# A change to a kernel

A Trainium2 kernel in raw Bass. Each change is traced through the code before it is run; then its result is given, and at the end why.

## The inputs

From the reference program:

~~~python
kernel_name = 'mk_gps_d1_gnn_r8_58dd70'
~~~

The reference program's inputs, by name, type and shape:

~~~text
x: float32 [1250, 1024]
src: int32 [40000]
dst: int32 [40000]
edge_weight: float32 [40000]
L0_gnn_W: float32 [1024, 1024]
L0_gnn_b: float32 [1024]
L0_mix_W_qkv: float32 [1024, 3072]
L0_mix_b_qkv: float32 [3072]
L0_mix_W_proj: float32 [1024, 1024]
L0_mix_b_proj: float32 [1024]
L0_ffn_router_weight: float32 [8, 1024]
L0_ffn_ff_pre_act_weight: float32 [8, 512, 1024]
L0_ffn_gate_weight: float32 [8, 512, 1024]
L0_ffn_ff_post_act_weight: float32 [8, 1024, 512]
~~~

## The kernel

This version passes the check below. Parts that the changes do not touch are left out, as marked.

~~~python
from contextlib import ExitStack, contextmanager
import concourse.bass as bass
from concourse import mybir
F32 = mybir.dt.float32
FR = mybir.dt.float32r
BF16 = mybir.dt.bfloat16
I32 = mybir.dt.int32
ALU = mybir.AluOpType
ACT = mybir.ActivationFunctionType
X = mybir.AxisListType.X
T = 1250
TT = 125
NT = T // TT
WIDE = 112
D = 1024
HC = D // 128
SC = 512
NG = 8
HG = 2
PAIRS = 4
KVW = 129
AW = 130
QCUT = [0, 4, 8, 10]
UNITS = 2 * NT + 3 * PAIRS
DEALT = [(1, 0), (1, 2), (1, 4), (1, 6), (2, 0)]
TAIL = [(0, 4), (0, 6), (1, 0), (1, 2), (1, 4)]
NE = 40000
# ... lines 28 to 34 stand in the diff
NCH = -(-((NE + NB * (CHUNK - 1)) // CHUNK) // 8) * 8
NGR = NCH // CG
KP = NCH // 4
START = 28
BW = 132
RB = 4
# ... lines 41 to 47 stand in the diff
FC = DFF // 128
CAP = 391
# ... lines 50 to 52 left out
LNEPS = 1e-05
class Count:
    def __init__(self, engine, sem):
        self.engine, self.sem, self.n = engine, sem, 0
    def then(self, instruction):
        instruction.then_inc(self.sem, 1)
        self.n = self.n + 1
        self.engine.wait_ge(self.sem, self.n)
# ... lines 61 to 64 left out
        before = self.n
# ... lines 66 to 69 left out
class Body:
    def __init__(self, count, base, per):
        self.count, self.base, self.k = count, base, 0
    def then(self, instruction):
        instruction.then_inc(self.count.sem, 1)
        self.k += 1
        self.count.engine.wait_ge(self.count.sem, self.base + self.k)
def build(nc, x, edges_c, w_c, wmain, bqkv, bg, wr_t, wpre, wgate, wpost, out, debug=None):
    with ExitStack() as ctx:
        names = [0]
        def at(off, shape, dt, name):
            t = nc.alloc_sbuf_tensor_at(name, shape, dt, offset=BASE + off)
            size = 4 if dt != BF16 else 2
            for n in shape[1:]:
                size *= n
            assert BASE + off + size <= nc.sbuf_usable_end, (name, BASE + off + size - nc.sbuf_usable_end)
            return t
        def sem(name):
            return ctx.enter_context(nc.semaphore(name))
# ... lines 89 to 91 left out
        A = 0
        SL = A + 81920
        RAW = SL + 32768
        WR = RAW + 16384
        RR = WR + NB * BW * 4 + 16
        RR = -(-RR // 32) * 32
        xt_hi = at(A, [128, NT, HC, 128], FR, "xt_hi")
        xt_lo = at(A + 40960, [128, NT, HC, 128], FR, "xt_lo")
# ... lines 100 to 127 stand in the diff
        sa = at(WR + 34656, [TT, 2, NT, 128], F32, "sa")
        kvblk = at(WR + 44896, [128, PAIRS, AW], F32, "kvblk")
        bkv = at(WR + 46976, [TT, 2, SC], F32, "bkv")
        bq = at(WR + 51072, [128, HG, PAIRS], F32, "bq")
        adj = at(WR, [TT, NB * BW], F32, "adj")
        s1_hi = at(WR, [128, 8, SC], FR, "s1_hi")
        s1_lo = at(WR + 16384, [128, 8, SC], FR, "s1_lo")
# ... lines 135 to 142 left out
        ident = at(take(512), [128, 128], F32, "ident")
        ones = at(take(512), [128, 128], F32, "ones")
        iota = at(take(500), [128, TT], F32, "iota")
# ... lines 146 to 150 left out
        rstd = at(take(8), [TT, 2], F32, "rstd")
        nrm = at(take(160), [TT, 4, NT], F32, "nrm")
        nsc = at(take(80), [TT, 2, NT], F32, "nsc")
        zt = at(take(32), [TT, 2, 2, 2], F32, "zt")
        CST = o
        rec_b = at(take(EC * 16), [TT, EC, 8], BF16, "rec_b")
# ... lines 157 to 160 left out
        tri = at(take(2 * TT), [TT, TT], BF16, "tri")
        last = at(take(4 * TT), [TT, TT], F32, "last")
        iotab = at(take(2 * NB), [TT, NB], BF16, "iotab")
        upto = at(take(8 * NB), [TT, 2, NB], F32, "upto")
        same = at(take(2 * BC * BC), [TT, BC, BC], BF16, "same")
        later = at(take(2 * BC * BC), [TT, BC, BC], BF16, "later")
# ... lines 167 to 224 left out
        rows = at(A + 57856, [CA, 4, D], F32, "rows")
        sg = at(CST, [128, 2, CAPR], F32, "sg")
        gf = at(CST + 3136, [128, 2, CAPR], F32, "gf")
        arow = [at(off, [CA, D], F32, f"arow{a}") for a, off in enumerate((o, A + 74240, WR + 45312, CST + 6272))]
        minus = at(EBO + 512, [128, 2 * NCH], BF16, "minus")
        P = ctx.enter_context(nc.psum_tensor("P", [128, 8, 512], F32))
        offs_d = dram("offs_d", [NCH], I32)
        woff_d = dram("woff_d", [NGR], I32)
        rec_d = dram("rec_d", [128 * NCH, 4])
# ... lines 234 to 240 stand in the diff
        act_step = sem("act_step")
        pool_step = sem("pool_step")
        var_ok = sem("var_ok")
        std_ok = sem("std_ok")
        xn_ok = sem("xn_ok")
        tr_done = sem("tr_done")
        hi_x = sem("hi_x")
        lo_x = sem("lo_x")
        ohb_ok = sem("ohb_ok")
        graph_mm = sem("graph_mm")
        gstep = sem("gstep")
        offs_st = sem("offs_st")
        offs_in = sem("offs_in")
        oh_ok = sem("oh_ok")
        upto_ok = sem("upto_ok")
# ... lines 256 to 258 left out
        raw_in = [sem(f"raw_in{i}") for i in range(4)]
        hi_ok = sem("hi_ok")
# ... lines 261 to 267 stand in the diff
        phik_ok = sem("phik_ok")
        kv_mm = sem("kv_mm")
# ... lines 270 to 273 left out
        at_evac = sem("at_evac")
# ... lines 275 to 282 left out
        rec_w = sem("rec_w")
# ... lines 284 to 337 left out
        x_v = x.rearrange("(i p) d -> p i d", p=TT)
# ... lines 339 to 345 left out
        def in_two(queue, dst, src, done):
            for r in (slice(0, WIDE), slice(WIDE, TT)):
                queue.dma_start(dst[r], src[r]).then_inc(done, 16)
# ... lines 349 to 352 left out
        def tile_of(xt, i, s):
            return xt[:, i, s, 0:TT] if isinstance(i, int) else xt[:, i, s, 0:TT + 1]
        block = ctx.enter_context(nc.Block())
        @block.sync
        def _(sp):
            def load_part(g, p, first=False):
                if not first:
                    sp.wait_ge(lo_ok, g * 8 + 2 * p - 6)
                sp.dma_start(raw[:, 2 * p:2 * p + 2, :], wm_v[:, g, 2 * p:2 * p + 2, :]).then_inc(raw_in[p], 16)
# ... lines 362 to 373 stand in the diff
            sp.wait_ge(offs_st, 32)
            sp.dma_start(woff[:, :], woff_d.rearrange("(o k) -> o k", o=1)).then_inc(offs_in, 16)
            for cg in range(HG):
                for k in range(1, 4):
                    load_group(cg * 3 + k)
                for j in range(PAIRS):
                    sp.wait_ge(at_evac, cg * 20 + 5 * j + 6)
                    sp.dma_start(attn_v[:, :, cg * PAIRS + j, :], sa[:, j % 2, :, :]).then_inc(sa_st[j % 2], 16)
            sp.wait_ge(phiq_ok, 24)
            sp.dma_start(poff[:, :], offs_d.rearrange("(o k) -> o k", o=1)).then_inc(offs_in, 16)
# ... lines 384 to 432 left out
        def _(act):
            in_two(act, ec[:, :, :], edges_c.rearrange("a p c -> p a c"), edges_in)
            in_two(act, wc[:, :], w_c, edges_in)
            def split_hi(g, dst, first=False, slots=range(8)):
                for s in slots:
                    act.wait_ge(raw_in[s // 2], g * 16 + 16)
# ... lines 439 to 468 stand in the diff
                    act.activation(e_b[0:TT, i % 2, :], t_b[0:TT, i % 2, :], ACT.Exp).then_inc(act_step, 1)
                    act.activation(t_b[0:TT, i % 2, :], t_b[0:TT, i % 2, :], ACT.Relu).then_inc(er, 1)
                    if i == NT - 2:
                        split_hi(cg * 3 + 1, s0_hi)
                split_hi(cg * 3 + 2, s0_hi)
# ... lines 474 to 478 left out
                for q in range(3 * PAIRS):
# ... lines 480 to 482 left out
                    act.wait_ge(proj, cg * UNITS + (2 * NT + q + 1))
                    if q >= 2:
                        act.wait_ge(phiq_ok, cg * 12 + (q - 1))
                    act.activation(e_b[:, q % 2, 0:m * TT].rearrange("p (i t) -> p i t", i=m),
                                   P[:, q % 4, 0:m * (TT + 1)].rearrange("p (i t) -> p i t", i=m)[:, :, 0:TT],
                                   ACT.Exp, bias=bq[:, cg, j:j + 1]).then_inc(act_step, 1)
                    act.activation(t_b[:, q % 2, 0:m * TT].rearrange("p (i t) -> p i t", i=m),
                                   P[:, q % 4, 0:m * (TT + 1)].rearrange("p (i t) -> p i t", i=m)[:, :, 0:TT],
                                   ACT.Relu, bias=bq[:, cg, j:j + 1]).then_inc(q_evac, 1)
            def weighted(k):
                act.wait_ge(ohd_ok, k + 1)
                for c in range(CG // 2):
                    act.activation(mvt[:, k % 2, c, 0:TT + 1], ohd[:, k % 2, c, 0:TT + 1], ACT.Copy,
                                   scale=rl_b[:, k * CG + c, 0:2].bitcast(F32)).then_inc(mva_ok, 1)
            def cleared(k):
                act.wait_ge(adj_sum, k + 3)
                act.copy(P[:, 4 + 2 * (k % 2):6 + 2 * (k % 2), 0:2 * BW],
                         blank_w[:, None, :].broadcast_to([128, 2, 2 * BW])).then_inc(zero_ok, 1)
            def y_high(i):
                act.wait_ge(y_in[i // YB], 32)
                act.copy(y_hi[:, i, 0:SC], yraw[:, i % YB, :]).then_inc(yh_ok, 1)
            def adj_hi(i, j):
                act.activation(w_hi[:, j, :], adj[:, bass.ds(i * (NT * BW) + j * BW, TT)], ACT.Copy,
                               scale=nsc[:, 0, j:j + 1]).then_inc(wh_ok, 1)
            act.wait_ge(phiq_ok, 24)
            for n in range(2 * NT):
# ... lines 509 to 518 left out
                act.wait_ge(proj, HG * UNITS + n + 1)
# ... lines 520 to 523 left out
                else:
                    act.copy(y_hi[:, n - NT, SC:], P[0:TT, n % 4, :]).then_inc(yh_ok, 1)
                    y_high(n - NT)
                if n == 2 * NT - 2:
                    act.wait_ge(ch_mm, NGR)
                    act.activation(rstd[:, 0:1], ones[0:TT, 0:1], ACT.Sqrt).then_inc(act_step, 1)
                    act.wait_ge(nrm_ok, 1)
                    act.activation(nrm[:, :, :], nrm[:, :, :], ACT.Sqrt).then_inc(nrm_sq, 1)
# ... lines 532 to 543 left out
            def root(i):
                act.wait_ge(var2, i + 1)
                act.activation(rstd[:, 0:1], rstd[:, 1:2], ACT.Sqrt).then_inc(std2, 1)
# ... lines 547 to 587 left out
            with act.Fori(0, NX - 1) as e:
                swiglu(e)
                for u in range(8):
                    ex_split_hi(e + 1, (u,))
                    a = 2 * (u % 4)
                    split_moe(e + 1, u // 4, (s0_hi, s1_hi)[u // 4], (a, a + 1))
                act.wait_ge(sg_ok, e * FC + FC)
                split_moe(e + 1, 2, s2_hi)
            swiglu(NX - 1)
        @block.gpsimd
# ... lines 598 to 605 stand in the diff
                                    pattern=[[-1, 128]], channel_multiplier=1).then_inc(const_ok, 1)
            nc.gpsimd.iota(iota[:, :], [[1, TT]], base=0, channel_multiplier=0,
                           allow_small_or_imprecise_dtypes=True).then_inc(const_ok, 1)
            nc.gpsimd.iota(pcol[:, :], [[0, 1]], base=1, channel_multiplier=1,
                           allow_small_or_imprecise_dtypes=True).then_inc(const_ok, 1)
            nc.gpsimd.iota(iotak[:, :], [[1, 4]], base=0, channel_multiplier=4,
                           allow_small_or_imprecise_dtypes=True).then_inc(const_ok, 1)
            nc.gpsimd.affine_select(out=trif[:, :], in_=ones[0:TT, 0:TT], compare_op=ALU.is_ge, fill=0.0, base=0,
                                    pattern=[[1, TT]], channel_multiplier=-1).then_inc(const_ok, 1)
            nc.gpsimd.affine_select(out=last[:, :], in_=ones[0:TT, 0:TT], compare_op=ALU.is_ge, fill=0.0, base=1 - TT,
                                    pattern=[[0, TT]], channel_multiplier=1).then_inc(const_ok, 1)
            nc.gpsimd.affine_select(out=laterf[:, :, :], in_=ones[0:TT, 0:BC * BC].rearrange("p (a b) -> p a b", a=BC),
                                    compare_op=ALU.is_ge, fill=0.0, base=0,
                                    pattern=[[-1, BC], [1, BC]], channel_multiplier=0).then_inc(const_ok, 1)
            nc.gpsimd.affine_select(out=lower[:, :], in_=ones[0:TT, 0:TT], compare_op=ALU.is_ge, fill=0.0, base=-1,
                                    pattern=[[-1, TT]], channel_multiplier=1).then_inc(const_ok, 1)
            o80 = ones[0:80, 0:80].rearrange("p (a b) -> p a b", a=8)
            steps.then(nc.gpsimd.affine_select(out=mask80[:, :, :], in_=o80, compare_op=ALU.is_ge, fill=0.0, base=0,
                                               pattern=[[-10, 8], [0, 10]], channel_multiplier=1))
            nc.gpsimd.affine_select(out=mask80[:, :, :], in_=mask80[:, :, :], compare_op=ALU.is_ge, fill=0.0, base=9,
                                    pattern=[[10, 8], [0, 10]], channel_multiplier=-1).then_inc(const_ok, 1)
            pool.wait_ge(const_ok, CONST)
            rz = rec_d.rearrange("(p k) f -> p (k f)", p=128).rearrange("p (r n) -> p r n", r=4)
# ... lines 629 to 641 stand in the diff
                pool.wait_ge(place_ok, b + 1)
                for k in range(b * BC, (b + 1) * BC):
                    pool.indirect_dma_start(out=rec_d, out_offset=bass.IndirectOffsetOnAxis(ap=place_e[:, k:k + 1], axis=0),
                                            in_=rec_b[:, k, :].bitcast(F32), in_offset=None, bounds_check=128 * NCH - 1,
                                            oob_is_err=True).then_inc(scat[b % 2], 16)
            for c in range(2):
                pool.wait_ge(scat[c], 16 * BC * NBLK // 2)
# ... lines 649 to 665 left out
            nc.gpsimd.memset(vo[:, :, :].bitcast(F32), 0.0).then_inc(const_ok, 1)
            nc.gpsimd.iota(io8[:, :], [[1, NX]], base=-NX, channel_multiplier=0,
                           allow_small_or_imprecise_dtypes=True).then_inc(const_ok, 1)
            nc.gpsimd.iota(token[:, 0, :, :], [[0, 2], [0, NT]], base=0, channel_multiplier=1,
                           allow_small_or_imprecise_dtypes=True).then_inc(const_ok, 1)
            nc.gpsimd.iota(token[:, 1, :, :], [[0, 2], [1, NT]], base=1, channel_multiplier=0,
                           allow_small_or_imprecise_dtypes=True).then_inc(const_ok, 1)
# ... lines 673 to 702 left out
        def _(dve):
            v = nc.vector
            steps = Count(dve, dve_step)
# ... lines 706 to 724 stand in the diff
                v.tensor_tensor(bkt_oh[:, b % 2, :, :], iotab[:, None, :].broadcast_to([TT, BC, NB]),
                                bkt[:, cols, None].broadcast_to([TT, BC, NB]), ALU.is_equal).then_inc(oh_ok, 1)
            def places(b):
                cols = slice(b * BC, (b + 1) * BC)
                dve.wait_ge(pre_mm, b + 1)
                v.tensor_copy(upto[:, b % 2, :], P[0:TT, 6 + b % 2, 0:NB]).then_inc(upto_ok, 1)
                if b + 1 < NBLK:
                    one_hot(b + 1)
                steps.then(v.tensor_tensor(same[:, :, :], bkt[:, cols, None].broadcast_to([TT, BC, BC]),
                                           bkt[:, None, cols].broadcast_to([TT, BC, BC]), ALU.is_equal))
                dve.wait_ge(upto_ok, b + 2)
                v.tensor_tensor(picked[:, :, :], bkt_oh[:, b % 2, :, :], upto[:, b % 2, None, :].broadcast_to([TT, BC, NB]), ALU.mult)
                steps.then(v.tensor_tensor(same[:, :, :], same[:, :, :], later[:, :, :], ALU.mult))
                v.tensor_reduce(pk[:, 0, :], picked[:, :, :], X, ALU.add)
                steps.then(v.tensor_reduce(ahead[:, :], same[:, :, :], X, ALU.add))
                steps.then(v.tensor_tensor(pk[:, 0, :], pk[:, 0, :], ahead[:, :], ALU.subtract))
                steps.then(v.tensor_scalar(pk[:, 1, :], pk[:, 0, :], 1.0 / CHUNK, -0.498, ALU.mult, ALU.add))
                steps.then(v.tensor_scalar(pk[:, 1, :], pk[:, 1, :], MAGIC, MAGIC, ALU.add, ALU.subtract))
                steps.then(v.scalar_tensor_tensor(out=pk[:, 0, :], in0=pk[:, 1, :], scalar=-float(CHUNK), in1=pk[:, 0, :],
                                                  op0=ALU.mult, op1=ALU.add))
                v.scalar_tensor_tensor(out=place_e[:, cols], in0=pk[:, 0, :], scalar=float(NCH), in1=pk[:, 1, :],
                                       op0=ALU.mult, op1=ALU.add).then_inc(place_ok, 1)
            def split_lo(g, hi, lo, slots=range(8)):
                for s in slots:
                    dve.wait_ge(hi_ok, g * 8 + (s + 1))
                    v.tensor_tensor(lo[:, s, :], raw[:, s, :], hi[:, s, :].bitcast(F32), ALU.subtract).then_inc(lo_ok, 1)
            def moments(st, src, var):
                for h in range(2):
                    ins = v.bn_stats(stats[:, h, :], src[:, h * SC:(h + 1) * SC])
                st.then(ins)
                v.memset(rstd[:, 0:1], 0.0)
                st.then(v.bn_aggr(mv[:, :], stats[:, :, :]))
                v.tensor_scalar(rstd[:, 1:2], mv[:, 1:2], LNEPS, None, ALU.add).then_inc(var, 1)
            def scaled(st, src, dst, std, n):
# ... lines 759 to 811 stand in the diff
                    dve.wait_ge(at_mm, cg * 20 + (u + 1))
                    pv = P[0:TT, 4 + u % 2, 0:2 * AW].rearrange("p (t c) -> p t c", t=2)
                    z = zt[:, u % 2, :, :]
                    st.then(v.tensor_scalar(z, pv[:, :, 128:130], 1e-6, None, ALU.add))
                    st.then(v.reciprocal(z, z))
                    if gg == 0 and (cg or j >= 2):
                        dve.wait_ge(sa_st[j % 2], cg * 32 + 16 * (j // 2))
                    for t in range(2):
                        ins = v.tensor_tensor(sa[:, j % 2, 2 * gg + t, :].rearrange("p (h m) -> p h m", h=2),
                                              pv[:, t, 0:128].rearrange("p (h m) -> p h m", h=2),
# ... lines 822 to 833 stand in the diff
                    v.tensor_tensor(t_b[0:TT, i % 2, :], P[0:TT, i % 4, :], bkv[:, 0, :], ALU.add).then_inc(kv_evac, 1)
                    if i >= 1:
                        dve.wait_ge(er, cg * NT + i)
                        v.scalar_tensor_tensor(out=phik[:, i - 1, :], in0=e_b[0:TT, (i - 1) % 2, :], scalar=1.0,
# ... lines 838 to 844 stand in the diff
                        dve.wait_ge(kv_mm, cg * NT + (i - 1))
                    v.tensor_tensor(vt[:, i % 2, :, 0:128], P[0:TT, (NT + i) % 4, :].rearrange("p (j c) -> p j c", j=PAIRS),
# ... lines 847 to 850 left out
                                               in1=t_b[0:TT, (NT - 1) % 2, :], op0=ALU.min, op1=ALU.add).then_inc(phik_ok, 1)
                    if i == NT - 2:
# ... lines 853 to 858 stand in the diff
                        src = P[r, 4 + h, 0:2 * KVW].rearrange("p (j c) -> p j c", j=2)
                        v.tensor_copy(kvblk[r, 2 * h:2 * h + 2, 64 * a:64 * a + 64], src[:, :, 64 * a:64 * a + 64]).then_inc(kvblk_ok, 1)
                        v.tensor_copy(kvblk[r, 2 * h:2 * h + 2, 128 + a:129 + a], src[:, :, 128:129]).then_inc(kvblk_ok, 1)
                for q in range(3 * PAIRS):
                    j, a = q // 3, QCUT[q % 3] * TT
                    n = QCUT[q % 3 + 1] * TT - a
                    if q == 3 * PAIRS - 1:
                        split_lo(cg * 3 + 3, s0_hi, s0_lo, range(0, 4))
                    dve.wait_ge(q_evac, cg * 12 + (q + 1))
                    if q % 3 == 0 and j >= 2:
                        dve.wait_ge(at_mm, cg * 20 + 5 * (j - 1))
                    ins = v.scalar_tensor_tensor(out=phiq[:, j % 2, a:a + n], in0=e_b[:, q % 2, 0:n], scalar=1.0,
                                                 in1=t_b[:, q % 2, 0:n], op0=ALU.min, op1=ALU.add)
                    ins.then_inc(phiq_ok, 1)
                    if q % 3 == 0 and j >= 1:
                        attention(cg, j - 1, st)
                    places_at(cg * UNITS + 2 * NT + q)
                    if cg == HG - 1 and q in (4, 5, 7, 8):
                        k = (4, 5, 7, 8).index(q)
                        v.memset(adj[:, k * ZEROS // 4:(k + 1) * ZEROS // 4], 0.0)
                split_lo(cg * 3 + 3, s0_hi, s0_lo, range(4, 8))
                attention(cg, PAIRS - 1, st)
            v.tensor_scalar(iota[:, :], iota[:, :], 1.0, None, ALU.add).then_inc(adj_sum, 1)
# ... lines 882 to 889 left out
            def one_hot(k, a, oh, done):
                v.tensor_tensor(oh[:, k % 2, :, 0:TT], iota[:, None, :].broadcast_to([128, CG, TT]),
                                rl_b[:, k * CG:(k + 1) * CG, a:a + 1].broadcast_to([128, CG, TT]),
                                ALU.is_equal).then_inc(done, 1)
            def y_low(i, h):
                dve.wait_ge(yh_ok, 2 * i + (2 - h))
                cols = slice(h * SC, (h + 1) * SC)
                if h:
                    v.tensor_tensor(y_lo[:, i, cols], P[0:TT, (NT + i) % 4, :], y_hi[:, i, cols].bitcast(F32), ALU.subtract).then_inc(g_evac, 1)
                else:
                    v.tensor_tensor(y_lo[:, i, cols], yraw[:, i % YB, :], y_hi[:, i, cols].bitcast(F32), ALU.subtract).then_inc(yl_ok, 1)
# ... lines 901 to 904 left out
            for n in range(2 * NT):
                for j in range(8):
                    for k in groups_at(n, j):
                        if k % RB == 0:
                            dve.reg_load(window, woff[0:1, k:k + RB])
                            first = [nc.snap(r, min_val=0, max_val=(NB - CG) * BW) for r in window]
# ... lines 911 to 915 left out
                        v.tensor_tensor(blocks, blocks, P[0:TT, 4 + 2 * (k % 2):6 + 2 * (k % 2), 0:2 * BW], ALU.add).then_inc(adj_sum, 1)
# ... lines 917 to 936 left out
            v.reciprocal(nsc[:, :, :], nsc[:, :, :]).then_inc(nsc_ok, 1)
            dve.wait_ge(nsc_ok, 1)
            def adj_lo(i):
                for j in range(NT):
                    dve.wait_ge(wh_ok, i * NT + (j + 1))
                    v.scalar_tensor_tensor(out=w_lo[:, j, :], in0=adj[:, bass.ds(i * (NT * BW) + j * BW, TT)],
                                           scalar=nsc[:, 0, j:j + 1], in1=w_hi[:, j, :].bitcast(F32),
                                           op0=ALU.mult, op1=ALU.subtract).then_inc(wl_ok, 1)
# ... lines 945 to 948 left out
            def residual(i, c, n_res, st):
# ... lines 950 to 957 left out
                scaled(st, xt2[:, c, :], at2[:, c, :], std2, n_res).then_inc(h2_ok, 1)
# ... lines 959 to 965 left out
            def ex_split_lo(e1, chunks=range(HC)):
                for h in chunks:
                    dve.wait_ge(exh, e1 * 8 + (h + 1))
                    v.tensor_tensor(ex_lo[:, h, :], P[:, h % 2, 0:CAPR], ex_hi[:, h, :].bitcast(F32), ALU.subtract).then_inc(exl, 1)
            def moe_lo(e, k, hi, lo, slots=range(8)):
                for q in slots:
                    dve.wait_ge(hi_ok, e * 24 + (MOE + 8 * k + q + 1))
                    v.tensor_tensor(lo[:, q, :], raw[:, q, :], hi[:, q, :].bitcast(F32), ALU.subtract).then_inc(lo_ok, 1)
# ... lines 974 to 982 left out
            v.tensor_tensor(s["pr"][:, :, :], s["lg"][:, :, :], per_token(s["m1"]), ALU.subtract).then_inc(dmax_ok, 1)
# ... lines 984 to 987 left out
            dve.wait_ge(const_ok, CONST + 2)
# ... lines 989 to 1018 left out
            v.tensor_tensor(vo[:, 0:NT, RW - NX:], s["v"][:, :, :], vo[:, 0:NT, 0:NX].bitcast(F32), ALU.subtract).then_inc(vo_ok, 1)
# ... lines 1020 to 1062 left out
            for r in range(2 * NT):
                ranked(r)
                for a, b in SEATS:
                    if r == 2 * b - 1:
                        dve.wait_ge(row_ok, r + 1)
                        if a == 0:
                            dve.wait_ge(const_ok, CONST + 4)
# ... lines 1070 to 1074 left out
            v.tensor_scalar(of_p[:, 0, :].bitcast(I32), found[:, 1, :], 0.0, None, ALU.max).then_inc(place_in, 1)
            steps.then(v.tensor_scalar(found[:, 2, :], found[:, 0, :], 0.0, 200000.0, ALU.is_lt, ALU.mult))
            v.tensor_tensor(of_p[:, 1, :].bitcast(I32), found[:, 1, :], found[:, 2, :], ALU.add).then_inc(place_in, 1)
# ... lines 1078 to 1094 left out
            def swiglu(e, st):
                for m in range(FC):
# ... lines 1097 to 1099 left out
                    v.tensor_tensor(g_lo[:, m, :], gf[:, m % 2, :], g_hi[:, m, :].bitcast(F32), ALU.subtract).then_inc(gl_ok, 1)
# ... lines 1101 to 1110 left out
            with dve.Fori(0, NX - 1) as e:
                swiglu(e, None)
                for u in range(9):
                    if u < 8:
                        ex_split_lo(e + 1, (u,))
                        hi, lo = ((s0_hi, s0_lo), (s1_hi, s1_lo))[u // 4]
# ... lines 1117 to 1124 left out
        def _(pe):
            mm = nc.tensor.matmul
            def three(out, lh, ll, rh, rl_, first, last):
                mm(out, lh, rh, start=first, stop=False)
# ... lines 1129 to 1140 stand in the diff
                         oh_s[:, 8 * k:8 * k + 8, :].rearrange("p a b -> p (a b)"), start=(k == 0), stop=(k == EC // 8 - 1))
            ins.then_inc(graph_mm, 1)
            def prefix(b):
                out = P[0:TT, 6 + b % 2, 0:NB]
                pe.wait_ge(oh_ok, b + 1)
                for c in range(BC):
# ... lines 1147 to 1166 stand in the diff
                        pe.wait_ge(lo_ok, g * 8 + (s + 1))
                    ins = three(out, tile_of(xt_hi, i, s), tile_of(xt_lo, i, s),
                                s0_hi[:, s, :], s0_lo[:, s, :], s == 0, s == 7)
# ... lines 1170 to 1174 left out
            def kv_tile(cg, i):
                pe.wait_ge(kv_evac, cg * 20 + (NT + i + 1))
                pe.wait_ge(phik_ok, cg * NT + (i + 1))
                if i == 0:
                    pe.wait_ge(at_evac, cg * 20 + 1)
# ... lines 1180 to 1186 left out
            def attend(cg, j, units=range(5)):
# ... lines 1188 to 1190 left out
                for gg in units:
                    u = 5 * j + gg
                    if u >= 2:
                        pe.wait_ge(at_evac, cg * 20 + u)
                    for t in range(2):
                        i = 2 * gg + t
                        ins = mm(P[0:TT, 4 + u % 2, t * AW:(t + 1) * AW], phiq[:, j % 2, i * TT:(i + 1) * TT],
                                 kvblk[:, j, :], start=True, stop=True)
                    ins.then_inc(at_mm, 1)
            for cg in range(HG):
                for i in range(NT):
                    if i >= 4:
                        pe.wait_ge(kv_evac, cg * 20 + (i - 3))
# ... lines 1204 to 1209 stand in the diff
                    if i == NT - 1:
                        pe.wait_ge(proj, cg * UNITS + (i + 1))
                        pe.nop().then_inc(w_used, 1)
                for i in range(NT):
                    pe.wait_ge(kv_evac, cg * 20 + (NT + i - 3))
                    def between(s, i=i, cg=cg):
                        prefix_at(cg * UNITS + NT + i, s)
                    ins = row_tile(P[0:TT, (NT + i) % 4, :], i, cg * 3 + 1, i == 0, i == NT - 1, between)
                    ins.then_inc(proj, 1)
                    if i == NT - 1:
                        pe.wait_ge(proj, cg * UNITS + (NT + i + 1))
# ... lines 1221 to 1224 left out
                for q in range(3 * PAIRS):
# ... lines 1226 to 1242 left out
                    if q == 3 * PAIRS - 1:
                        pe.wait_ge(proj, cg * UNITS + UNITS)
# ... lines 1245 to 1247 left out
            def chunk_group(k, spot):
# ... lines 1249 to 1263 left out
                for c in range(CG):
                    if c < CG // 2:
                        pe.wait_ge(mva_ok, k * CG // 2 + c + 1)
# ... lines 1267 to 1271 left out
            def spots_of(k):
                if k == 0:
                    pe.wait_ge(offs_in, 32)
# ... lines 1275 to 1277 left out
            for n in range(2 * NT):
# ... lines 1279 to 1289 left out
                if i == NT - 1:
                    pe.wait_ge(proj, HG * UNITS + n + 1)
# ... lines 1292 to 1441 left out
~~~

## The check

Each version is built for the chip and then run in the instruction-level simulator with its race detector on. The run must end, and the outputs must be finite and agree with the reference within bounds. A version can fail by a data race, a semaphore race, a deadlock, NaN or inf, wrong values, a read of memory that it has not written, or a refusal by the build. The simulator fills memory that was never written with NaN and refuses most reads of bytes that still belong to an earlier tile.

## Change 1, to the kernel above

~~~diff
--- before.py
+++ after.py
@@ -28,7 +28,7 @@
 EC = NE // TT
 BC = 10
 NBLK = EC // BC
-HEADB = 4
+STATS = [(0, 2), (2, 3), (3, 5), (5, 7), (7, 9), (9, 10)]
 NB = NT * NT
 CHUNK = 128
 CG = 4
@@ -41,7 +41,7 @@
 ZEROS = 46 * BW
 YB = 8
 MAGIC = 1.5 * 2.0**23
-CONST = 12
+CONST = 11
 NX = 8
 SEATS = [(0, 8), (8, NT)]
 DFF = 512
@@ -100,28 +100,32 @@
         s0_hi = at(SL, [128, 8, SC], FR, "s0_hi")
         s0_lo = at(SL + 16384, [128, 8, SC], FR, "s0_lo")
         raw = at(RAW, [128, 8, SC], F32, "raw")
-        xin = at(WR, [TT, 2, D], F32, "xin")
-        ec = at(WR + 8192, [TT, 2, EC], I32, "ec")
-        wc = at(WR + 10752, [TT, EC], F32, "wc")
-        tc = at(WR + 12032, [TT, 2, EC], F32, "tc")
-        oh_d = at(WR + 14592, [TT, EC, NT], BF16, "oh_d")
-        oh_s = at(WR + 20992, [TT, EC, NT], BF16, "oh_s")
-        hq = at(WR + 27392, [80, 8, NT], F32, "hq")
-        mask80 = at(WR + 27712, [80, 8, NT], F32, "mask80")
-        hs = at(WR + 28032, [80, NT], F32, "hs")
-        sel80 = at(WR + 28096, [80, NT], F32, "sel80")
-        hsel = at(WR + 28160, [80, NT, NT], F32, "hsel")
-        nch = at(WR + 28576, [TT, NB], F32, "nch")
-        incl = at(WR + 29088, [TT, NB], F32, "incl")
-        base = at(WR + 29600, [TT, NB], F32, "base")
-        iotak = at(WR + 30112, [KP, 4], F32, "iotak")
-        ge = at(WR + 30144, [KP, 4, NB], F32, "ge")
-        offk = at(WR + 31744, [KP, 4], I32, "offk")
-        low_b = at(WR + 32704, [KP, 1], F32, "low_b")
-        slot = at(WR + 32736, [KP, 2, 4], F32, "slot")
-        woffk = at(WR + 32768, [KP, 1], I32, "woffk")
-        trif = at(WR + 31776, [TT, TT], F32, "trif")
-        laterf = at(WR + 32288, [TT, BC, BC], F32, "laterf")
+        xin = at(A + 40960, [TT, NT, D], F32, "xin")
+        ec = at(WR, [TT, 2, EC], I32, "ec")
+        wc = at(WR + 2560, [TT, EC], F32, "wc")
+        tc = at(WR + 3840, [TT, 2, EC], F32, "tc")
+        oh_d = at(WR + 6400, [TT, EC, NT], BF16, "oh_d")
+        oh_s = at(WR + 12800, [TT, EC, NT], BF16, "oh_s")
+        hq = at(WR + 24640, [80, 8, NT], F32, "hq")
+        mask80 = at(WR + 24960, [80, 8, NT], F32, "mask80")
+        hs = at(WR + 25280, [80, NT], F32, "hs")
+        sel80 = at(WR + 25344, [80, NT], F32, "sel80")
+        hsel = at(WR + 25408, [80, NT, NT], F32, "hsel")
+        nch = at(WR + 25824, [TT, NB], F32, "nch")
+        incl = at(WR + 26336, [TT, NB], F32, "incl")
+        base = at(WR + 26848, [TT, NB], F32, "base")
+        iotak = at(WR + 27360, [KP, 4], F32, "iotak")
+        ge = at(WR + 27392, [KP, 4, NB], F32, "ge")
+        offk = at(WR + 28992, [KP, 4], I32, "offk")
+        low_b = at(WR + 29952, [KP, 1], F32, "low_b")
+        slot = at(WR + 29984, [KP, 2, 4], F32, "slot")
+        woffk = at(WR + 30016, [KP, 1], I32, "woffk")
+        trif = at(WR + 29024, [TT, TT], F32, "trif")
+        laterf = at(WR + 29536, [TT, BC, BC], F32, "laterf")
+        statx = at(WR + 30048, [TT, NT, 2, 6], F32, "statx")
+        mvx = at(WR + 30528, [TT, NT, 2], F32, "mvx")
+        rsx = at(WR + 30624, [TT, NT], F32, "rsx")
+        nbx = at(WR + 30688, [TT, NT], F32, "nbx")
         phik = at(WR, [TT, NT, SC], F32, "phik")
         vt = at(WR + 20480, [TT, 2, PAIRS, KVW], F32, "vt")
         phiq = at(WR + 24640, [128, 2, T], F32, "phiq")
@@ -234,7 +238,7 @@
         attn_d = dram("attn_d", [T, D])
         y_d = dram("y_d", [T, D])
         h2_d = dram("h2_d", [T, D])
-        x_in = [sem(f"x_in{i}") for i in range(2)]
+        x_in = [sem(f"x_in{i}") for i in range(NT)]
         edges_in = sem("edges_in")
         const_ok = sem("const_ok")
         dve_step = sem("dve_step")
@@ -261,7 +265,7 @@
         lo_ok = sem("lo_ok")
         w_used = sem("w_used")
         bias_in = sem("bias_in")
-        bias_free = sem("bias_free")
+        nb_ok = sem("nb_ok")
         proj = sem("proj")
         kv_evac = sem("kv_evac")
         er = sem("er")
@@ -362,12 +366,11 @@
             def load_group(g, first=False):
                 for p in range(4):
                     load_part(g, p, first)
-            for c in range(2):
-                in_two(sp, xin[:, c, :], x_v[:, c, :], x_in[c])
+            for i in range(3):
+                in_two(sp, xin[:, i, :], x_v[:, i, :], x_in[i])
             load_group(0, first=True)
-            for i in range(2, NT):
-                sp.wait_ge(tr_done, i - 1)
-                in_two(sp, xin[:, i % 2, :], x_v[:, i, :], x_in[i % 2])
+            for i in range(3, NT):
+                in_two(sp, xin[:, i, :], x_v[:, i, :], x_in[i])
             sp.wait_ge(gstep, 2)
             sp.dma_start(offs_d.rearrange("(p k) -> p k", p=KP), offk[:, :]).then_inc(offs_st, 16)
             sp.dma_start(woff_d.rearrange("(p k) -> p k", p=KP), woffk[:, :]).then_inc(offs_st, 16)
@@ -439,30 +442,42 @@
                     if not first:
                         act.wait_ge(w_used, g * 8 + (s - 7))
                     act.copy(dst[:, s, :], raw[:, s, :]).then_inc(hi_ok, 1)
-            split_hi(0, s0_hi, first=True)
-            def norm_root(i):
-                act.wait_ge(var_ok, i + 1)
-                act.activation(rstd[:, 0:1], rstd[:, 1:2], ACT.Sqrt).then_inc(std_ok, 1)
-            def norm_hi(c, i):
+            def norm_root(b):
+                lo, hi = STATS[b]
+                act.wait_ge(var_ok, b + 1)
+                act.activation(rsx[:, lo:hi], mvx[:, lo:hi, 1], ACT.Sqrt).then_inc(std_ok, 1)
+            def norm_rows(b):
+                act.wait_ge(nb_ok, b + 1)
+                for i in range(*STATS[b]):
+                    act.activation(xin[:, i, :], xin[:, i, :], ACT.Identity, scale=rsx[:, i:i + 1], bias=nbx[:, i:i + 1]).then_inc(xn_ok, 1)
+            def norm_hi(i):
                 act.wait_ge(tr_done, i + 1)
                 act.copy(xt_hi[:, i, :, 0:TT].rearrange("p (b h) t -> p b h t", b=2),
-                         P[:, 2 * c:2 * c + 2, 0:500].rearrange("p b (h t) -> p b h t", h=4)).then_inc(hi_x, 1)
-            norm_root(0)
-            for i in range(1, NT):
-                norm_root(i)
-                norm_hi((i - 1) % 2, i - 1)
-            norm_hi(1, NT - 1)
+                         P[:, 4:6, 0:500].rearrange("p b (h t) -> p b h t", h=4)).then_inc(hi_x, 1)
             def bias_rows(cg):
                 for k in range(2):
                     act.dma_start(bkv[:, k, :], bqkv[cg * SC + (k + 1) * D:cg * SC + (k + 1) * D + SC].partition_broadcast(TT)).then_inc(bias_in, 16)
-            act.wait_ge(bias_free, 1)
             bias_rows(0)
             act.dma_start(bq[:, :, :], bqkv[0:D].rearrange("(g j p) -> p g j", p=128, g=HG),
                           allow_slow_non_contiguous=True).then_inc(bias_in, 16)
+            norm_root(0)
+            norm_rows(0)
+            norm_hi(0)
+            split_hi(0, s0_hi, first=True)
+            norm_root(1)
+            norm_rows(1)
             for cg in range(HG):
                 if cg == 0:
                     act.wait_ge(rec_zero, 32)
                 for i in range(NT):
+                    if cg == 0 and i + 1 < NT:
+                        norm_hi(i + 1)
+                        b = i // 2 + 2
+                        if b < len(STATS):
+                            if i % 2 == 0:
+                                norm_root(b)
+                            else:
+                                norm_rows(b)
                     act.wait_ge(kv_evac, cg * 20 + (i + 1))
                     if i >= 2:
                         act.wait_ge(phik_ok, cg * NT + (i - 1))
@@ -598,8 +613,7 @@
         def _(pool):
             steps = Count(pool, pool_step)
             nc.gpsimd.memset(minus[:, :], -1.0).then_inc(const_ok, 1)
-            for xt in (xt_hi, xt_lo):
-                nc.gpsimd.memset(xt[:, :, :, TT:TT + 1].bitcast(F32), 0.0).then_inc(const_ok, 1)
+            nc.gpsimd.memset(xt_hi[:, :, :, TT:TT + 1].bitcast(F32), 0.0).then_inc(const_ok, 1)
             steps.then(nc.gpsimd.memset(ident[:, :], 0.0))
             steps.then(nc.gpsimd.memset(ones[:, :], 1.0))
             nc.gpsimd.affine_select(out=ident[:, :], in_=ident[:, :], compare_op=ALU.not_equal, fill=1.0, base=0,
@@ -629,13 +643,6 @@
             for c in range(2):
                 pool.dma_start(rz[:, 2 * c:2 * c + 2, :],
                                minus[:, :].bitcast(F32)[:, None, :].broadcast_to([128, 2, NCH])).then_inc(rec_zero, 16)
-            pool.wait_ge(edges_in, 64)
-            nc.gpsimd.tensor_copy(rec_b[:, :, 0:2].bitcast(F32), wc[:, :, None])
-            nc.gpsimd.memset(rec_b[:, :, 7:8], 0.0)
-            steps.then(nc.gpsimd.tensor_copy(rec_b[:, :, 2], wc[:, :]))
-            steps.then(nc.gpsimd.tensor_tensor(wc[:, :], wc[:, :], rec_b[:, :, 2], ALU.subtract))
-            steps.then(nc.gpsimd.tensor_copy(rec_b[:, :, 3], wc[:, :]))
-            nc.gpsimd.tensor_tensor(rec_b[:, :, 4], wc[:, :], rec_b[:, :, 3], ALU.subtract).then_inc(rec_w, 1)
             pool.wait_ge(rec_w, 1)
             pool.wait_ge(rec_zero, 32)
             for b in range(NBLK):
@@ -706,19 +713,49 @@
             def floor_div(dst, src, by, add=0.0):
                 steps.then(v.tensor_scalar(dst, src, 1.0 / by, add / by - 0.498, ALU.mult, ALU.add))
                 steps.then(v.tensor_scalar(dst, dst, MAGIC, MAGIC, ALU.add, ALU.subtract))
+            v.memset(vt[:, :, :, 128:129], 1.0).then_inc(at_evac, 1)
+            v.memset(kvblk[:, :, :], 0.0)
+            steps.then(v.memset(zt[:, :, :, :], 0.0))
+            dve.wait_ge(const_ok, CONST)
+            v.tensor_copy(iotab[:, :], iota[0:TT, 0:NB])
+            v.tensor_copy(tri[:, :], trif[:, :])
+            v.tensor_copy(later[:, :, :], laterf[:, :, :])
+            steps.then(v.tensor_reduce(sel80[:, :], ident[0:80, 0:80].rearrange("p (a b) -> p b a", a=8), X, ALU.add))
+            def row_stats(b):
+                lo, hi = STATS[b]
+                for i in range(lo, hi):
+                    dve.wait_ge(x_in[i], 32)
+                    for h in range(2):
+                        ins = v.bn_stats(statx[:, i, h, :], xin[:, i, h * SC:(h + 1) * SC])
+                steps.then(ins)
+                for i in range(lo, hi):
+                    ins = v.bn_aggr(mvx[:, i, :], statx[:, i, :, :])
+                steps.then(ins)
+                v.tensor_scalar(mvx[:, lo:hi, 1], mvx[:, lo:hi, 1], LNEPS, None, ALU.add).then_inc(var_ok, 1)
+            def row_scales(b):
+                lo, hi = STATS[b]
+                dve.wait_ge(std_ok, b + 1)
+                steps.then(v.reciprocal(rsx[:, lo:hi], rsx[:, lo:hi]))
+                v.scalar_tensor_tensor(out=nbx[:, lo:hi], in0=mvx[:, lo:hi, 0], scalar=-1.0, in1=rsx[:, lo:hi],
+                                       op0=ALU.mult, op1=ALU.mult).then_inc(nb_ok, 1)
+            def norm_lo(i):
+                dve.wait_ge(hi_x, i + 1)
+                v.tensor_tensor(xt_lo[:, i, :, 0:TT].rearrange("p (b h) t -> p b h t", b=2),
+                                P[:, 4:6, 0:500].rearrange("p b (h t) -> p b h t", h=4),
+                                xt_hi[:, i, :, 0:TT].bitcast(F32).rearrange("p (b h) t -> p b h t", b=2),
+                                ALU.subtract)
+                v.memset(xt_lo[:, i, :, TT:TT + 1].bitcast(F32), 0.0).then_inc(lo_x, 1)
+            row_stats(0)
+            row_scales(0)
             dve.wait_ge(edges_in, 64)
             for a in range(2):
                 floor_div(tc[:, a, :], ec[:, a, :], TT)
                 v.scalar_tensor_tensor(out=rec_b[:, :, 6 - a], in0=tc[:, a, :], scalar=-float(TT), in1=ec[:, a, :],
                                        op0=ALU.mult, op1=ALU.add)
             v.scalar_tensor_tensor(out=bkt[:, :], in0=tc[:, 1, :], scalar=float(NT), in1=tc[:, 0, :], op0=ALU.mult, op1=ALU.add)
-            dve.wait_ge(const_ok, CONST)
             for a, o10 in ((0, oh_s), (1, oh_d)):
                 v.tensor_tensor(o10[:, :, :], iota[0:TT, None, 0:NT].broadcast_to([TT, EC, NT]),
                                 tc[:, a, :, None].broadcast_to([TT, EC, NT]), ALU.is_equal).then_inc(ohb_ok, 1)
-            v.tensor_copy(iotab[:, :], iota[0:TT, 0:NB])
-            v.tensor_copy(tri[:, :], trif[:, :])
-            steps.then(v.tensor_copy(later[:, :, :], laterf[:, :, :]))
             v.tensor_scalar(rec_b[:, :, 5:7], rec_b[:, :, 5:7], 1.0, None, ALU.add)
             def one_hot(b):
                 cols = slice(b * BC, (b + 1) * BC)
@@ -759,53 +796,37 @@
                 dve.wait_ge(std, n)
                 st.then(v.reciprocal(rstd[:, 0:1], rstd[:, 0:1]))
                 return v.tensor_scalar(dst, src, mv[:, 0:1], rstd[:, 0:1], ALU.subtract, ALU.mult)
-            def norm_lo(c, i):
-                dve.wait_ge(hi_x, i + 1)
-                v.tensor_tensor(xt_lo[:, i, :, 0:TT].rearrange("p (b h) t -> p b h t", b=2),
-                                P[:, 2 * c:2 * c + 2, 0:500].rearrange("p b (h t) -> p b h t", h=4),
-                                xt_hi[:, i, :, 0:TT].bitcast(F32).rearrange("p (b h) t -> p b h t", b=2),
-                                ALU.subtract).then_inc(lo_x, 1)
-            def norm_tile(st, c, i, arrived):
-                dve.wait_ge(x_in[c], arrived)
-                moments(st, xin[:, c, :], var_ok)
-                scaled(st, xin[:, c, :], xin[:, c, :], std_ok, i + 1).then_inc(xn_ok, 1)
-                norm_lo(1 - c, i - 1)
-            dve.wait_ge(x_in[0], 32)
-            moments(steps, xin[:, 0, :], var_ok)
-            scaled(steps, xin[:, 0, :], xin[:, 0, :], std_ok, 1).then_inc(xn_ok, 1)
+            v.memset(rec_b[:, :, 7:8], 0.0)
+            v.tensor_copy(rec_b[:, :, 0:2].bitcast(F32), wc[:, :, None])
+            steps.then(v.tensor_copy(rec_b[:, :, 2], wc[:, :]))
+            steps.then(v.tensor_tensor(wc[:, :], wc[:, :], rec_b[:, :, 2], ALU.subtract))
+            steps.then(v.tensor_copy(rec_b[:, :, 3], wc[:, :]))
+            v.tensor_tensor(rec_b[:, :, 4], wc[:, :], rec_b[:, :, 3], ALU.subtract).then_inc(rec_w, 1)
             dve.wait_ge(graph_mm, 1)
-            v.tensor_reduce(sel80[:, :], ident[0:80, 0:80].rearrange("p (a b) -> p b a", a=8), X, ALU.add)
             steps.then(v.tensor_tensor(hq[:, :, :], P[0:80, 7, 0:80].rearrange("p (a b) -> p a b", a=8), mask80[:, :, :], ALU.mult))
             steps.then(v.tensor_reduce(hs[:, :], hq[:, :, :].rearrange("p a b -> p b a"), X, ALU.add))
             v.tensor_tensor(hsel[:, :, :], sel80[:, :, None].broadcast_to([80, NT, NT]),
                             hs[:, None, :].broadcast_to([80, NT, NT]), ALU.mult).then_inc(gstep, 1)
-            for i in range(1, NT):
-                norm_tile(steps, i % 2, i, 32 * (i // 2 + 1))
-                if i == 1:
-                    dve.wait_ge(graph_mm, 2)
-                    steps.then(v.tensor_scalar(nch[:, :], P[0:TT, 7, 128:128 + NB], 1.0, None, ALU.max))
-                    floor_div(nch[:, :], nch[:, :], CHUNK, CHUNK - 1.0)
-                    steps.then(v.tensor_tensor_scan(incl[:, :], nch[:, :], nch[:, :], 0.0, ALU.add, ALU.max))
-                    steps.then(v.tensor_tensor(nch[:, :], incl[:, :], nch[:, :], ALU.subtract))
-                    v.tensor_scalar(base[:, :], nch[:, :], float(CHUNK), None, ALU.mult).then_inc(upto_ok, 1)
-                    one_hot(0)
-                    steps.then(v.tensor_tensor(ge[:, :, :], iotak[:, :, None].broadcast_to([KP, 4, NB]),
-                                               incl[0:KP, None, :].broadcast_to([KP, 4, NB]), ALU.is_ge))
-                    steps.then(v.tensor_reduce(iotak[:, :], ge[:, :, :], X, ALU.add))
-                    steps.then(v.tensor_scalar(low_b[:, :], iotak[:, 0:1], float(NB - CG), None, ALU.min))
-                    steps.then(v.tensor_scalar(slot[:, 0, :], iotak[:, :], float(NB - 1), low_b[:, 0:1], ALU.min, ALU.subtract))
-                    steps.then(v.tensor_scalar(slot[:, 1, :], slot[:, 0, :], 2.0, float(512 - 2 * BW), ALU.is_ge, ALU.mult))
-                    v.scalar_tensor_tensor(out=offk[:, :], in0=slot[:, 0, :], scalar=float(BW), in1=slot[:, 1, :], op0=ALU.mult, op1=ALU.add)
-                    v.tensor_scalar(woffk[:, :], low_b[:, :], float(BW), None, ALU.mult).then_inc(gstep, 1)
-                if i >= 3 and i % 2:
-                    places((i - 3) // 2)
-            norm_lo(1, NT - 1)
+            row_stats(1)
+            dve.wait_ge(graph_mm, 2)
+            steps.then(v.tensor_scalar(nch[:, :], P[0:TT, 7, 128:128 + NB], 1.0, None, ALU.max))
+            floor_div(nch[:, :], nch[:, :], CHUNK, CHUNK - 1.0)
+            steps.then(v.tensor_tensor_scan(incl[:, :], nch[:, :], nch[:, :], 0.0, ALU.add, ALU.max))
+            steps.then(v.tensor_tensor(nch[:, :], incl[:, :], nch[:, :], ALU.subtract))
+            v.tensor_scalar(base[:, :], nch[:, :], float(CHUNK), None, ALU.mult).then_inc(upto_ok, 1)
+            one_hot(0)
+            steps.then(v.tensor_tensor(ge[:, :, :], iotak[:, :, None].broadcast_to([KP, 4, NB]),
+                                       incl[0:KP, None, :].broadcast_to([KP, 4, NB]), ALU.is_ge))
+            steps.then(v.tensor_reduce(iotak[:, :], ge[:, :, :], X, ALU.add))
+            places(0)
+            steps.then(v.tensor_scalar(low_b[:, :], iotak[:, 0:1], float(NB - CG), None, ALU.min))
+            steps.then(v.tensor_scalar(slot[:, 0, :], iotak[:, :], float(NB - 1), low_b[:, 0:1], ALU.min, ALU.subtract))
+            steps.then(v.tensor_scalar(slot[:, 1, :], slot[:, 0, :], 2.0, float(512 - 2 * BW), ALU.is_ge, ALU.mult))
+            v.scalar_tensor_tensor(out=offk[:, :], in0=slot[:, 0, :], scalar=float(BW), in1=slot[:, 1, :], op0=ALU.mult, op1=ALU.add)
+            v.tensor_scalar(woffk[:, :], low_b[:, :], float(BW), None, ALU.mult).then_inc(gstep, 1)
+            row_scales(1)
+            norm_lo(0)
             split_lo(0, s0_hi, s0_lo)
-            dve.wait_ge(offs_in, 16)
-            dve.wait_ge(rec_w, 1)
-            v.memset(vt[:, :, :, 128:129], 1.0).then_inc(at_evac, 1)
-            v.memset(kvblk[:, :, :], 0.0).then_inc(bias_free, 1)
-            v.memset(zt[:, :, :, :], 0.0).then_inc(gstep, 1)
             def attention(cg, j, st):
                 for gg in range(5):
                     u = 5 * j + gg
@@ -822,12 +843,20 @@
                                               z[:, t, :, None].broadcast_to([TT, 2, 64]), ALU.mult)
                     ins.then_inc(at_evac, 1)
             def places_at(u):
-                if u % 2 == 0 and HEADB + u // 2 < NBLK:
-                    places(HEADB + u // 2)
+                if u % 2 and (u + 1) // 2 < NBLK:
+                    places((u + 1) // 2)
             for cg in range(HG):
                 st = steps
                 dve.wait_ge(bias_in, 48 + 32 * cg)
                 for i in range(NT):
+                    if cg == 0 and i + 1 < NT:
+                        b = i // 2 + 2
+                        if i % 2 and b < len(STATS):
+                            row_scales(b)
+                        norm_lo(i + 1)
+                        if i % 2 == 0 and b < len(STATS):
+                            row_stats(b)
+                    places_at(cg * UNITS + i)
                     dve.wait_ge(proj, cg * UNITS + (i + 1))
                     if i >= 2:
                         dve.wait_ge(phik_ok, cg * NT + (i - 1))
@@ -838,7 +867,6 @@
                                                in1=t_b[0:TT, (i - 1) % 2, :], op0=ALU.min, op1=ALU.add).then_inc(phik_ok, 1)
                     if i == NT - 2:
                         split_lo(cg * 3 + 1, s0_hi, s0_lo)
-                    places_at(cg * UNITS + i)
                 for i in range(NT):
                     dve.wait_ge(proj, cg * UNITS + (NT + i + 1))
                     if i >= 2:
@@ -853,6 +881,8 @@
                         split_lo(cg * 3 + 2, s0_hi, s0_lo)
                     places_at(cg * UNITS + NT + i)
                 dve.wait_ge(kv_mm, cg * NT + NT)
+                if cg == 0:
+                    dve.wait_ge(offs_in, 16)
                 for h in range(2):
                     for a in range(2):
                         r = slice(64 * a, 64 * a + 64)
@@ -1129,12 +1159,15 @@
                 mm(out, lh, rl_, start=False, stop=False)
                 return mm(out, ll, rh, start=False, stop=last)
             pe.wait_ge(const_ok, CONST)
-            def norm_transposes(c, i):
+            def norm_transposes(i):
                 pe.wait_ge(xn_ok, i + 1)
+                if i:
+                    pe.wait_ge(lo_x, i)
                 for h in range(HC):
-                    ins = nc.tensor.transpose(P[:, 2 * c + h // 4, (h % 4) * TT:(h % 4 + 1) * TT],
-                                              xin[:, c, h * 128:(h + 1) * 128], ident[0:TT, 0:TT])
+                    ins = nc.tensor.transpose(P[:, 4 + h // 4, (h % 4) * TT:(h % 4 + 1) * TT],
+                                              xin[:, i, h * 128:(h + 1) * 128], ident[0:TT, 0:TT])
                 ins.then_inc(tr_done, 1)
+            norm_transposes(0)
             pe.wait_ge(ohb_ok, 2)
             for k in range(EC // 8):
                 ins = mm(P[0:80, 7, 0:80], oh_d[:, 8 * k:8 * k + 8, :].rearrange("p a b -> p (a b)"),
@@ -1147,20 +1180,14 @@
                     mm(out, tri[:, :], bkt_oh[:, b % 2, c, :], start=(c == 0), stop=False)
                 pe.wait_ge(upto_ok, b + 1)
                 mm(out, last[:, :], upto[:, (b - 1) % 2, :] if b else base[:, :], start=False, stop=True).then_inc(pre_mm, 1)
-            norm_transposes(0, 0)
             pe.wait_ge(gstep, 1)
             mm(P[0:TT, 7, 128:128 + NB], ones[0:80, 0:TT], hsel[:, :, :].rearrange("p a b -> p (a b)"),
                start=True, stop=True).then_inc(graph_mm, 1)
-            for i in range(1, NT):
-                if i >= 2:
-                    pe.wait_ge(lo_x, i - 1)
-                norm_transposes(i % 2, i)
-                if i == 2 or (i >= 3 and i % 2):
-                    prefix((i - 1) // 2)
-            pe.wait_ge(lo_x, NT)
+            prefix(0)
+            pe.wait_ge(lo_x, 1)
             def prefix_at(u, s):
-                if u % 2 == 0 and s == 3 and u and HEADB + u // 2 < NBLK:
-                    prefix(HEADB + u // 2)
+                if u % 2 == 0 and s == 4 and u // 2 + 1 < NBLK:
+                    prefix(u // 2 + 1)
             def row_tile(out, i, g, first, last, between=None):
                 for s in range(8):
                     if first:
@@ -1204,6 +1231,8 @@
                     def between(s, i=i, cg=cg):
                         if cg:
                             last_pair(cg - 1, i, s)
+                        if cg == 0 and s == 0 and i + 1 < NT:
+                            norm_transposes(i + 1)
                         prefix_at(cg * UNITS + i, s)
                     ins = row_tile(P[0:TT, i % 4, :], i, cg * 3, i == 0, i == NT - 1, between)
                     ins.then_inc(proj, 1)
~~~

### Trace

1. The hunks, in diff order.
- Constants: `HEADB` goes, `STATS` (six batches over ten tiles) comes, and `CONST` goes 12→11.
- SBUF: `xin` becomes [TT,10,D] on `xt_lo`'s bytes. The setup buffers shift within WR, and `statx`, `mvx`, `rsx`, `nbx` are new.
- Semaphores: `x_in` is per tile; `bias_free` is replaced by `nb_ok`.
- SP: all x loads are issued with no reuse wait.
- ACT: normalization is batched and interleaved into the K loop, and the bias DMAs come earlier.
- Pool: the `xt_lo` memset and the weight splitting are removed.
- DVE: memsets and constant copies are hoisted; `row_stats` and `row_scales` are new and `norm_lo` is rewritten; `rec_w` moves here; `places_at` is re-indexed; the `offs_in` wait moves.
- PE: transposes use banks 4 and 5 and run from `between`; prefixes are re-indexed.

2. `const_ok` count. Pool now increments for minus, xt_hi, ident, iota, pcol, iotak, trif, last, laterf, lower and mask80, which is 11. This equals `CONST`. The later waits are relative to it (`CONST + 2`, `CONST + 4`) and shift with it.

3. SBUF in bytes from WR. ec is 0–2560, wc to 3840, tc to 6400, oh_d to 12800, oh_s to 19200. phik (0–20480) covers these, and DVE has passed `graph_mm` 1 before writing phik. vt is 20480–24608 and touches no setup buffer, so its early memset is free. hq starts at 24640 and nbx ends at 30728, all under phiq (24640–34640). offk (28992) and woffk (30016) are read by DMAs. phiq is first written after `dve.wait_ge(offs_in, 16)`, which follows SP's `offs_st` 32. That overlay is ordered. bkv (46976–51072) and bq meet no setup buffer that is printed.

4. xin over xt_lo. Both have a 4096-byte stride per tile, so xt_lo[i] lies exactly on xin[i]. The chain is DMA, stats, ACT scaling (`xn_ok`), PE transposes (`tr_done` i+1), ACT `hi_x` i+1, then DVE writes xt_lo[i]. The pad column 125 is memset last and carries the `lo_x` increment. The overwrite of xin[i] is ordered.

5. PSUM. Transposes write banks 4 and 5; `norm_transposes(i)` waits for `lo_x` i, so DVE and ACT have finished with tile i-1. K projections use banks 0–3, prefixes 6 and 7. `kv_tile(0,0)` reuses 4 and 5 after `kv_evac` 11, and DVE runs `norm_lo(9)` long before that. Prefix(1) in bank 7 waits for `oh_ok` 2, which comes after DVE's read of the counts there. No bank clash appears.

6. Does the interleave deadlock? At i=0 PE runs transposes(1) with `xn_ok` 2 and `lo_x` 1 both available. ACT does norm_hi(1) and root(2); DVE does norm_lo(1) and stats(2). At i=1 DVE does scales(2), norm_lo(2) and places(1), where `pre_mm` 2 comes from prefix(1) at PE u=0. ACT rows(2) gives `xn_ok` 5, and transposes(3) at i=2 needs 4. At i=7, b=5: scales(5) and rows(5) give tile 9, and transposes(9) at i=8 needs `xn_ok` 10. No cycle is seen.

7. What orders PE's projection reads with the new per-tile writes? The removed PE block ended with `pe.wait_ge(lo_x, NT)`, so all ten tiles of xt_hi and xt_lo were complete before projection. The replacement is `pe.wait_ge(lo_x, 1)`, which covers only tile 0. Later `lo_x` waits exist only inside `norm_transposes(i)`, as `if i: pe.wait_ge(lo_x, i)`.

8. First trips. During K tile 0, s=0, `between` calls `norm_transposes(1)`, waiting for `lo_x` 1. Tile 1 then starts with `first` false, so no `lo_ok` wait, and with i<4 there is no `kv_evac` wait. The printed part of row_tile goes straight to `ins = three(out, tile_of(xt_hi, i, s), tile_of(xt_lo, i, s), ...`. The call to `between` stands among left-out lines after it. If it is made there, tile 1 s=0 reads xt_hi[1] and xt_lo[1] before any wait on `lo_x` 2.

9. Could a call to `between` ahead of the matmul close it? Tile i would then be covered by `norm_transposes(i + 1)` waiting for `lo_x` i+1, for i=1..8. At i=9 the guard `i + 1 < NT` is false, so no transpose and no `lo_x` wait occurs. The last threshold asked for is 9, from transposes(9). Tile 9 needs `lo_x` 10.

10. Does another wait cover tile 9? At i=9 PE waits for `kv_evac` 6, incremented by DVE in iteration 5. Prefix(5), at i=8 s=4, waits for `oh_ok` 6 and `upto_ok` 6; places(4) at u=7 supplies `oh_ok` 6 and places(4)'s copy supplies `upto_ok` 6. DVE issues `norm_lo(9)` in iteration 8, after both. `xn_ok` 10 precedes the transposes, so it says nothing of ACT's copy or DVE's subtraction. Hence the write of xt_lo[9] by DVE, and of xt_hi[9] by ACT, is unordered with PE's reads. The Trainium skill's architecture page states that engines run in parallel and synchronize only through semaphores. The hazard stands under either placement.

11. Neighbours of the moved DVE copies. The old `steps.then(v.tensor_copy(later...` stood directly before `v.tensor_scalar(rec_b[:, :, 5:7], rec_b[:, :, 5:7], 1.0, ...)`. Now the write of `rec_b[:, :, 5]` (a=1) is followed by bkt and two is_equal operations with no wait on this engine, then by that read. The VectorE page of the Trainium skill says the DRAIN does not make a same-engine read-after-write safe, though one intervening operation removed the staleness measured there. A detector that works by semaphores would find this pair unordered as well, and earlier in the program.

12. Remaining places. Pool's `rec_w` wait covers the rec_b columns now written by DVE. `bias_in` still reaches 48. The nbx and rsx reads wait for `nb_ok`, and var/std alternate per batch correctly.

13. Counts, space and deadlock hold. Two missing orders remain: the rec_b read-after-write, and the projection reads of freshly normalized tiles, certain at least for tile 9 from the printed waits. The forecast is that the race detector stops this version on unordered accesses.

Verdict before the run: it fails with a data race (chance of passing: 5 in 100).

### Result

The version failed with a data race.

~~~text
RaceCondition: Single-core race (core 0)
READ(rec_b_104) without proper synchronization with prior op WRITE(rec_b_104) which is DVE instruction #22, but this READ is only synchronized with DVE instructions through #21.
Prior Instruction I-3637 : DVE TensorScalarPtr wait:S[dve_step]>=9 out=[dt.bfloat16@rec_b_104_set+5:[[2560, 125], [8, 320]]] in=[dt.float32@tc_57_set+320:[[640, 125], [1, 320]], -125, dt.int32@ec_55_set+320:[[640, 125], [1, 320]]] op0=AluOpType.mult reverse0=False op1=AluOpType.add reverse1=False apply_transpose=False is_tensor_scalar_addr=False is_scalar_tensor_tensor=True is_tensor_tensor_scan=False negate_second_output=False 
Current Instruction I-3641 : DVE TensorScalarPtr out=[dt.bfloat16@rec_b_104_set+5:[[2560, 125], [8, 320], [1, 2]]] in=[dt.bfloat16@rec_b_104_set+5:[[2560, 125], [8, 320], [1, 2]], 1] op0=AluOpType.add reverse0=False op1=AluOpType.bypass reverse1=False apply_transpose=False is_tensor_scalar_addr=False is_scalar_tensor_tensor=False is_tensor_tensor_scan=False negate_second_output=False 
~~~

## Trying a fix

Step 11 found this: I-3637, DVE #22, writes `rec_b` column 5; I-3641 reads it while synchronized only through #21. Counting the intervening `bkt` write in `steps` restores that order. Steps 9 and 10's `lo_x` gap is mended too, with a wait before each first-group K tile.

~~~diff
--- before.py
+++ after.py
@@ -753,5 +753,5 @@
                 v.scalar_tensor_tensor(out=rec_b[:, :, 6 - a], in0=tc[:, a, :], scalar=-float(TT), in1=ec[:, a, :],
                                        op0=ALU.mult, op1=ALU.add)
-            v.scalar_tensor_tensor(out=bkt[:, :], in0=tc[:, 1, :], scalar=float(NT), in1=tc[:, 0, :], op0=ALU.mult, op1=ALU.add)
+            steps.then(v.scalar_tensor_tensor(out=bkt[:, :], in0=tc[:, 1, :], scalar=float(NT), in1=tc[:, 0, :], op0=ALU.mult, op1=ALU.add))
             for a, o10 in ((0, oh_s), (1, oh_d)):
                 v.tensor_tensor(o10[:, :, :], iota[0:TT, None, 0:NT].broadcast_to([TT, EC, NT]),
@@ -1235,4 +1235,6 @@
                             norm_transposes(i + 1)
                         prefix_at(cg * UNITS + i, s)
+                    if cg == 0:
+                        pe.wait_ge(lo_x, i + 1)
                     ins = row_tile(P[0:TT, i % 4, :], i, cg * 3, i == 0, i == NT - 1, between)
                     ins.then_inc(proj, 1)
~~~

Waiting for the `bkt` write also covers the earlier column write in DVE order. Tile i's `lo_x` i+1 comes from transposes issued during tile i-1, and DVE reaches that `norm_lo` before waiting for `proj` i, so no wait cycle arises. No space or shared count changes. The remaining risk is an order hidden behind the first race, perhaps in a left-out line; a pass is more likely than not. Chance of passing: 77 in 100.

The patched version deadlocked.

~~~text
DeadlockException: Deadlock detected!
simulate(): machine quiescent with 41 timeline(s) still parked — deadlock:
  core 0 I-2371: parked on SemWait { wait: SyncWait { sync_type: semaphore, id: 129, ant_name: Some("place_ok"), wait_mode: sem_ge_imm, wait_value: Some(13), wait_reg: None }, receive_overhead_ns: 8 }
  core 0 I-239: parked on SemWait { wait: SyncWait { sync_type: semaphore, id: 149, ant_name: Some("at_evac"), wait_mode: sem_ge_imm, wait_value: Some(6), wait_reg: None }, receive_overhead_ns: 0 }
  core 0 I-4190: parked on SemWait { wait: SyncWait { sync_type: semaphore, id: 148, ant_name: Some("at_mm"), wait_mode: sem_ge_imm, wait_value: Some(3), wait_reg: None }, receive_overhead_ns: 7 }
  core 0 I-4192: parked on DeviceAcquire { device: Engine { engine: DVE, component: WAIT_STAGE }, role: OTHER, parts: DeviceParts { mask: 65535, mode: 0 } }
[cut]
~~~

### A second try, on top of the first

The first races are gone, and a deadlock they hid shows. Pool I-2371 needs `place_ok` 13, from `places(12)`. The new `places_at` runs that at u=23, so in DVE's q=3, behind `attention(0, 0)`. DVE I-4190 is parked there on `at_mm` 3, unit 2; SP I-239 wants `at_evac` 6, from unit 4. The message is cut before any PE line. PE likely waits in `prefix(13)`, at u=24, s=4, for `oh_ok` 14, which `places(12)` raises, while unit 2 stands later in PE's order. The former indexing had q=4's prefix use a placement from q=2, ahead of attention. The same cycle threatens q=9 and the second column group. One repair is to raise `oh_ok` before DVE enters attention; moving `places_at` up does so at all these places.

~~~diff
--- before.py
+++ after.py
@@ -901,7 +901,7 @@
                                                  in1=t_b[:, q % 2, 0:n], op0=ALU.min, op1=ALU.add)
                     ins.then_inc(phiq_ok, 1)
+                    places_at(cg * UNITS + 2 * NT + q)
                     if q % 3 == 0 and j >= 1:
                         attention(cg, j - 1, st)
-                    places_at(cg * UNITS + 2 * NT + q)
                     if cg == HG - 1 and q in (4, 5, 7, 8):
                         k = (4, 5, 7, 8).index(q)
~~~

`places(12)` waits for `pre_mm` 13, issued in PE's q=2 before pair 0's units can start, so the moved call should not wait on attention. At q=6 and q=8 the prefixes need attention finished no earlier than the passing kernel did. Totals and buffers stay the same. The left-out PE schedule and the cut message leave some doubt, as does any later race still hidden. Chance of passing: 80 in 100.

The patched version passed the check.

The pass confirms the three hunks together; none was tested alone, and nothing ran on a chip. The patch cures the faults, though `places` now precedes attention's units; `pe.wait_ge(lo_x, 1)` is now redundant. "The first races are gone": only the `rec_b` race had been reported. The PE order in try two rested on left-out lines.

## Why change 1 failed

The rule behind the message is that a same-engine read-after-write on DVE needs a completion wait (or an explicit drain). Before the change, `steps.then(v.tensor_copy(later[:, :, :], laterf[:, :, :]))` supplied it: a wait on a later DVE instruction covered the earlier write. Hoisting that copy lost the wait.

The Trainium skill's VectorE page also says DRAIN does not make such a pair safe, but that one intervening DVE operation removed the staleness it measured. Three stand here, so likely only the checker objects; no chip run shows it.

The deadlock follows another rule: on two in-order engines, an increment must not stand behind a wait whose release the other engine issues only after waiting for that increment. The former indexing gave each Q-loop prefix a placement from two units before, u-2; the change leaves one unit, u-1, and at q=3 attention stood ahead of that placement. That PE issues the later attention units after the prefix is likely, since those lines are left out; the pass after the reorder agrees with it.

The trace in hindsight. Step 11 decided the race: the column 5 write, the operations between, the moved wait, and its place earlier in the program all hold. Step 6 followed only the first K loop, so step 13's claim that deadlock holds had no support for the Q loop, and the second run refuted it. The trace had to compare, for each prefix, the unit of the placement it needs with the attention call in the same DVE pass.

Step 8 leaned on the left-out place of the `between` call. Steps 9 and 10 removed that dependence for tile 9, where the highest `lo_x` asked for is 9 and 10 is needed. No run reported this second race, since the wait was patched before any run reached it, yet it follows from the printed waits. The patched version asks for `lo_x` i+1 before every first-group K tile. That race crosses engines, so no DVE queue order would protect it on a chip.

To carry over. When instructions are moved, check whether one of them carried a wait that covered an earlier write whose reader stays behind. When a wait for all tiles becomes a wait for the first, check each later tile, the last included, for its own threshold. When a producer call is re-indexed closer to its consumer, check every loop it runs in for a blocking call ahead of it.
